# A change to a kernel

A Trainium2 kernel in raw Bass. Each change is traced through the code before it is run; then its result is given, and at the end why.

## The inputs

From the reference program:

~~~python
kernel_name = 'mk_hybrid_d1_jaxref_r8_098fc5'
~~~

The reference program's inputs, by name, type and shape:

~~~text
L0_attn_a_x: float32 [2, 1024, 128]
L0_attn_a_w_in: float32 [384, 128]
L0_attn_a_kernel_offsets: float32 [16, 16]
L0_attn_a_kernel_amplitudes: float32 [16, 16]
L0_attn_a_kernel_sharpness: float32 [16, 16]
L0_attn_b_W_in: float32 [128, 772]
L0_attn_b_conv_w: float32 [4, 512]
L0_attn_b_conv_b: float32 [512]
L0_attn_b_dt_bias: float32 [4]
L0_attn_b_A_log: float32 [4]
L0_attn_b_D: float32 [4]
L0_attn_b_norm_w: float32 [256]
L0_attn_b_W_out: float32 [256, 128]
L0_ffn_router_w: float32 [64, 128]
L0_ffn_correction_bias: float32 [64]
L0_ffn_up_w: float32 [64, 128, 64]
L0_ffn_down_w: float32 [64, 64, 128]
L0_ffn_shared_up_w: float32 [128, 256]
L0_ffn_shared_down_w: float32 [256, 128]
~~~

## The kernel

This version passes the check below. Parts that the changes do not touch are left out, as marked.

~~~python
import math
import struct
from contextlib import ExitStack
import concourse.bass as bass
from concourse import mybir
ALU = mybir.AluOpType
ACT = mybir.ActivationFunctionType
AX_X = mybir.AxisListType.X
F32 = mybir.dt.float32
BF16 = mybir.dt.bfloat16
F16 = mybir.dt.float16
F32R = mybir.dt.float32r
# ... lines 13 to 56 left out
    m.after = m.sb("after", [P, P])
# ... lines 58 to 196 left out
class Router:
# ... lines 198 to 201 left out
    def load(self, eng, router_w, correction_bias):
        eng.dma_start(self.rw[:], router_w).then_inc(self.rw_in, 16)
        eng.dma_start(self.cbias[:], correction_bias.rearrange("(a e) -> a e", a=1).broadcast_to([P, E_ALL])
                      ).then_inc(self.cbias_in, 16)
class FfnHead:
    def __init__(self, m, tag, b, tiles, router, xh, xl, c_rows, banks, plan, entry=None, spare=False):
        self.m, self.b, self.t, self.router, self.plan, self.spare = m, b, tiles, router, plan, spare
# ... lines 209 to 211 left out
        self.before = None
# ... lines 213 to 228 left out
    def tensor_program(self, pe):
        m, nc, t, at, router = self.m, self.m.nc, self.t, self.plan, self.router
# ... lines 231 to 237 left out
        for k in range(HT // 2):
            yield at.logits[k]
            if k == 0:
                pe.wait_ge(self.xnT_ready, QH)
                if self.before is None:
                    pe.wait_ge(router.rw_in, 16)
                    nc.tensor.transpose(self.c_bank[:, 0:E_ALL], router.rw[:], m.ident[0:E_ALL, 0:E_ALL]
                                        ).then_inc(router.turned, 1)
                    pe.wait_ge(router.ready, 1)
            for tile in (2 * k, 2 * k + 1):
                last = nc.tensor.matmul(self.logit_bank[:, tile * E_ALL:(tile + 1) * E_ALL],
                                        t.xnT[:, tile * P:(tile + 1) * P], router.rwT[:], start=True, stop=True)
# ... lines 250 to 285 left out
    def vector_program(self, v):
        nc, t, at, router = self.m.nc, self.t, self.plan, self.router
# ... lines 288 to 311 left out
        if self.before is None:
            v.wait_ge(router.turned, 1)
            nc.vector.tensor_copy(router.rwT[:], self.c_bank[:, 0:E_ALL]).then_inc(router.ready, 1)
# ... lines 315 to 323 left out
        if self.before is None:
            v.wait_ge(router.cbias_in, 16)
# ... lines 326 to 330 left out
        ch.link(tt(sfc, score, router.cbias[:].unsqueeze(1).broadcast_to([P, HT, E_ALL]), ALU.add))
# ... lines 332 to 415 left out
def moe_ffn(m, tag, router_w, correction_bias, c_rows, first_done=False, out=None):
    nc = m.nc
    with ExitStack() as stage:
# ... lines 419 to 432 left out
        router = Router(m, sb, tag)
# ... lines 434 to 436 left out
        heads = [None if first_done and b == 0 else
                 FfnHead(m, tag, b, tiles, router, xh[b][:], xl[b][:], c_rows, banks, AMONG_UNITS) for b in range(HALVES)]
# ... lines 439 to 564 left out
        with nc.Block() as block:
            @block.sync
            def _(sp):
# ... lines 568 to 573 left out
                router.load(sp, router_w, correction_bias)
# ... lines 575 to 593 left out
BATCH = 2
L = T // BATCH
LT = L // P
# ... lines 597 to 611 left out
PHASE_PAIRS = 16
PHASES = 2 * ITERS
AHEAD = 22
TURN_FIRST_AFTER = PHASE_PAIRS + 1
# ... lines 616 to 621 left out
def step_columns(s, u):
    lh, mb = s // LT, LT - 1 - s % LT
    return lh * BANK - mb * P - u * HALF + L - HALF
class Pair:
    def __init__(self, n):
        self.n, self.phase, p = n, n // PHASE_PAIRS, n % PHASE_PAIRS
        self.it, self.lh = self.phase // 2, self.phase % 2
        self.b, self.g = self.it % BATCH, self.it // BATCH
        self.hp, self.lbq, self.mh = p // 8, p % 8 // 2, p % 2
        self.lb = self.lh * (LT // 2) + self.lbq
        self.last = p == PHASE_PAIRS - 1
def pairs_of_step(S):
    return [n for n in (AHEAD + 2 * S, AHEAD + 2 * S + 1) if n < PHASE_PAIRS * PHASES]
# ... lines 635 to 645 left out
        for S in range(ALL_STEPS):
# ... lines 647 to 669 left out
        self.cut = slice(t0, t0 + n)
# ... lines 671 to 709 left out
def attention(m, x, w_in, offsets, amplitudes, sharpness, up_w, down_w, shared_up_w, shared_down_w,
              router_w, correction_bias, c_rows, early):
    nc = m.nc
    with ExitStack() as stage:
        before = ExitStack()
# ... lines 715 to 717 left out
        def sb(name, shape, dt=F32):
            return m.sb(f"at_{name}", shape, dt, stage)
        def sem(name):
            return m.sem(f"at_{name}")
        kd = nc.dram_tensor("k_parts", [HEADS, QK_ROWS, T], BF16).ap()
        qd = nc.dram_tensor("q_parts", [HEADS, QK_ROWS, T], BF16).ap()
        bias_d = nc.dram_tensor("bias_rows", [2, HEADS, 2 * L], F16).ap()
        bias_lo, bias_hi = (bias_d[k] for k in range(2))
        s1 = m.ps("at_rows", [P, SLOTS, BANK], ctx=stage)
        s2 = m.ps("at_cols", [P, 2, 2, BANK], ctx=stage)
        pv = m.ps("at_pv", [P, BANK], ctx=stage)
        xn, xnT = pre("xn", [P, NT, D]), pre("xnT", [D, T])
        wraw, wT = pre("wraw", [P, 3, D]), pre("wT", [D, 3, D])
        HG = HEADS * KERNELS // P
        off, amp, shp = pre("off", [P, HG]), pre("amp", [P, HG]), pre("shp", [P, HG])
        gau = pre("gau", [P, HG, 2 * L])
        ramp_i = gau[:, 0, :].bitcast(mybir.dt.int32)
        amp_mask, amp_of = pre("amp_mask", [P, HG, 2 * HEADS]), pre("amp_of", [P, HG, 2 * HEADS])
        b_hi, b_lo = pre("b_hi", [P, BANK], F16), pre("b_lo", [P, BANK], F16)
        parts = pre("parts", [P, BATCH, 2, PIECES, L], BF16)
        norms = [RowNorm(m, f"at{b}", xn, b * LT, LT) for b in range(BATCH)]
        before.close()
        allot_weights(m)
        m.x0 = [m.sb(f"x0_{k}", [D, TH], F32R, early) for k in ("high", "low")]
        m.stage = stage
        v_nat = sb("v_nat", [P, NT, D])
        q_st = sb("q_stack", [P, BATCH, 2, 2, BANK], BF16)
        k_st = sb("k_stack", [P, BATCH, 2, L], BF16)
        vst = sb("v_stack", [P, BATCH, LT, G4, 32])
        two_ones, warm = sb("two_ones", [32, P]), sb("warm", [P, 1])
        t_col = sb("table_cols", [P, G4, COL_W], F16)
        t_max = sb("table_max", [P, G4, MAX_W], F16)
        prob = sb("prob", [P, 2, G4, BANK])
        ramp = t_max[:].rearrange("p h n -> p (h n)")[:, 0:4 * L].bitcast(F32)
        rest, whole = prob[:, 0, :, :], prob[:, 1, :, :]
        raw = sb("raw_weights", [P, 2, 2, WCOLS])
        mx = sb("maxima", [P, MAXIMA, 2])
        mtop = sb("mtop", [P, 3, MAXIMA])
        negm = sb("negm", [P, 2, PIECES, HP_MAXIMA], BF16)
        negT = sb("negT", [PIECES * MAXIMA, P], BF16)
        oT = sb("oT", [P, BANK])
        rden = sb("rden", [P, QT, G4])
        onorm = sb("onorm", [P, QT, G4, HD])
        w_loaded, small_loaded = sem("w_loaded"), sem("small_loaded")
        x_in = [sem(f"x_in{q}") for q in range(NQ)]
        turned, xnT_ready = sem("turned"), sem("xnT_ready")
        w_turned, w_ready = sem("w_turned"), sem("w_ready")
        ramp_made, square_ready, gauss_ready = sem("ramp_made"), sem("square_ready"), sem("gauss_ready")
        mask_made, amp_ready, signs = sem("mask_made"), sem("amp_ready"), sem("signs_ready")
        bias_ready, b_hi_ready, b_lo_ready = sem("bias_ready"), sem("b_hi_ready"), sem("b_lo_ready")
        b_hi_out, b_lo_out = sem("b_hi_out"), sem("b_lo_out")
        proj_done, proj_read = sem("proj_done"), sem("proj_read")
        whole_ready, rest_ready = sem("whole_ready"), sem("rest_ready")
        high_first, high_ready = sem("high_first"), sem("high_ready")
        mid_ready, low_ready = sem("mid_ready"), sem("low_ready")
        stored = [sem("parts_out0"), sem("parts_out1")]
        v_done, v_copied = sem("v_done"), sem("v_copied")
        ones_made, ones_in = sem("ones_made"), sem("ones_in")
        vst_preset, v_ready = sem("vst_preset"), sem("v_ready")
        rest_out = sem("parts_out_rest")
        stack_in = [sem("stack_in_even"), sem("stack_in_odd")]
        max_tab_in = [sem(f"max_tab_in{hp}") for hp in range(2)]
        tab_in = [sem(f"tab_in{c}") for c in range(CHUNKS)]
        fills, slots_free = sem("slots_filled"), sem("slots_free")
        m_order, negm_ready = sem("m_order"), sem("negm_ready")
        max_in = [sem("max_in_low"), sem("max_in_high")]
        cols_ready, exp_done, pv_done = sem("cols_ready"), sem("exp_done"), sem("pv_done")
        oT_ready, o_order, x_added = sem("oT_ready"), sem("o_order"), sem("x_added")
        stats_taken = sem("stats_taken")
        raw_in = [sem("raw_in_even"), sem("raw_in_odd")]
        raw_high, raw_low = sem("raw_high"), sem("raw_low")
        slots = Slots()
        router = Router(m, sb, "at")
        tiles = HeadTiles(sb, v_nat[:, 0:HT, :], v_nat[:, HT:NT, :].rearrange("p t d -> p (t d)"),
                          [raw[:, i, j, :].rearrange("p (t e) -> p t e", e=E_ALL) for i in range(2) for j in range(2)])
        free = [s1[:, k, :] for k in slots.others]
        entry = {"var": (stats_taken, LT), "rows": (v_ready, ITERS), "turn": (slots_free, slots.pairs_over),
                 "score": (raw_low, 2 * len(WEIGHT_STEPS))}
        head = FfnHead(m, "f1", 0, tiles, router, m.x0[0][:], m.x0[1][:], c_rows, (free, free[1], free[0]),
                       AMONG_STEPS, entry, spare=True)
# ... lines 798 to 803 stand in the diff
        def proj_bank(n):
            return s2[:, n % 4 // 2, n % 2, :]
        def v_bank(g):
            return pv[:] if g == 0 else proj_bank(g - 1)
        def part(n, piece):
            q = n // 2
            return parts[:, q // 2, n % 2, piece, q % 2 * BANK:(q % 2 + 1) * BANK]
        def takes(s, c):
            return step_columns(s, 1) < (c + 1) * CW and step_columns(s, 0) + BANK > c * CW
        chunk_ends = [max(s for s in range(STEPS) if takes(s, c)) for c in range(CHUNKS)]
        chunk_starts = [min(s for s in range(STEPS) if takes(s, c)) for c in range(CHUNKS)]
        def store_piece(eng, b, kind, piece, cut, out):
            at = [r for r, term in enumerate(TERMS) if term[1 - kind] == piece]
            step = at[1] - at[0] if len(at) > 1 else 1
            rows = (kd, qd)[kind][:, :, b * L:(b + 1) * L].rearrange("h (d r) l -> (h d) r l", d=HD)
            src = parts[cut, b, kind, piece, :].unsqueeze(1).broadcast_to([cut.stop - cut.start, len(at), L])
            eng.dma_start(rows[cut, at[0]:at[-1] + 1:step, :], src).then_inc(out, 16)
        def store_bias(eng, to, b_rows, out, c):
            eng.dma_start(to[:, c * BANK:(c + 1) * BANK], b_rows[32 * c:32 * c + HEADS, :]).then_inc(out, 16)
        def toeplitz(row, h0, nh, parts, c0, n):
            a = row[h0:h0 + nh, c0:c0 + n]
            return bass.AP(tensor=a.tensor, offset=a.offset, ap=[[1, parts], [2 * L, nh], [1, n]])
        def load_max_tables(eng, g, hp):
            for h in (2 * hp, 2 * hp + 1):
                eng.dma_start(t_max[:, h:h + 1, :],
                              toeplitz(bias_hi, G4 * g + h, 1, P, 0, MAX_W)).then_inc(max_tab_in[hp], 16)
        def load_table(eng, g, c):
            for r, row in ((0, bias_hi), (HALF, bias_lo)):
                eng.dma_start(t_col[r:r + HALF, :, c * CW:(c + 1) * CW],
                              toeplitz(row, G4 * g, G4, HALF, c * CW, CW)).then_inc(tab_in[c], 16)
        def load_q(eng, g, b, lh):
            for j in range(2):
                c0 = b * L + lh * BANK
                eng.dma_start(q_st[HALF * j:HALF * j + QK_ROWS, b, lh, :, :],
                              qd[G4 * g + j:G4 * g + G4:2, :, c0:c0 + BANK].rearrange("h r l -> r h l")
                              ).then_inc(stack_in[b], 16)
        def send_maxima(eng, phase, halves=(0, 1)):
            eng.wait_ge(slots_free, slots.end["maxima", phase])
            b, lh = phase // 2 % 2, phase % 2
            for j in halves:
                r = HALF * j + QK_ROWS
                n = PIECES * HP_MAXIMA
                eng.dma_start(q_st[r:r + PIECES, b, lh, :, :].rearrange("p h (t l) -> p (h t) l", l=P),
                              negT[j * n:(j + 1) * n, :]).then_inc(max_in[lh], 16)
        def load_k(eng, g, b, c0, n):
            for j in range(2):
                eng.dma_start(k_st[HALF * j:HALF * j + QK_ROWS, b, :, c0:c0 + n],
                              kd[G4 * g + j:G4 * g + G4:2, :, b * L + c0:b * L + c0 + n].rearrange("h r l -> r h l")
                              ).then_inc(stack_in[b], 16)
        def load_weights(eng, k):
            up, down = raw[:, k % 2, 0, :], raw[:, k % 2, 1, :]
            if k == 0:
                eng.dma_start(up[:, 0:SHARED * P], shared_up_w).then_inc(raw_in[0], 16)
                eng.dma_start(down[:, 0:SHARED * P].rearrange("p (s d) -> p s d", s=SHARED),
                              shared_down_w.rearrange("(s p) d -> p s d", p=P)).then_inc(raw_in[0], 16)
                return
            e = 2 * WPAIRS * (k - 1)
            eng.dma_start(up.rearrange("p (e i) -> p e i", i=HID),
                          up_w[e:e + 2 * WPAIRS].rearrange("e d i -> d e i")).then_inc(raw_in[k % 2], 16)
            eng.dma_start(down.rearrange("p (n d) -> p n d", d=D),
                          down_w[e:e + 2 * WPAIRS].rearrange("(n a) i d -> (a i) n d", a=2)).then_inc(raw_in[k % 2], 16)
        def weight_cut(k):
            return slice(0, SHARED) if k == 0 else slice(SHARED + WPAIRS * (k - 1), SHARED + WPAIRS * k)
        with nc.Block() as block:
            @block.sync
            def _(sp):
                rows = x.rearrange("b (q t p) d -> (b q) p t d", p=P, t=QT)
                for q in range(NQ):
                    sp.dma_start(m.x[:, QT * q:QT * (q + 1), :], rows[q]).then_inc(x_in[q], 16)
                pieces = list(enumerate((high_ready, mid_ready, low_ready)))
                sp.wait_ge(high_first, 2)
                for piece, ready in pieces:
                    sp.wait_ge(ready, 4 if piece else 2)
                    for kind in range(2):
                        store_piece(sp, 0, kind, piece, slice(0, G4 * HD), stored[0])
                    if piece == 0:
                        sp.wait_ge(b_hi_ready, 1)
                        for c in range(2, 4):
# ... lines 882 to 893 stand in the diff
                sp.wait_ge(ones_made, 1)
                for j in range(2):
                    r = HALF * j + QK_ROWS
                    sp.dma_start(k_st[r:r + PIECES].rearrange("p b h l -> p (b h l)").bitcast(F32)
                                 .rearrange("p (n c) -> p n c", c=P),
                                 two_ones[0:PIECES, :].unsqueeze(1).broadcast_to([PIECES, BATCH * L // P, P])
                                 ).then_inc(ones_in, 16)
                sp.wait_ge(b_hi_out, 64)
                sp.wait_ge(b_lo_out, 64)
                for c in range(CHUNKS):
                    load_table(sp, 0, c)
                for piece, ready in pieces:
# ... lines 906 to 911 stand in the diff
                for lh in range(2):
                    load_q(sp, 0, 1, lh)
                sp.wait_ge(rest_out, 16 * STORES)
                for S in range(ALL_STEPS):
                    it, s = S // STEPS, S % STEPS
                    b, g = it % BATCH, it // BATCH
                    more = g + 1 < HEAD_GROUPS
                    if phase_turned_in(S) is not None:
                        send_maxima(sp, phase_turned_in(S))
                    if S in WEIGHT_STEPS:
                        k = WEIGHT_STEPS.index(S)
                        if k >= 2:
                            sp.wait_ge(raw_low, 2 * (k - 1))
                        load_weights(sp, k)
                    if more:
                        for p in map(Pair, pairs_of_step(S)):
                            if p.b == 1 and p.lh == 1 and p.lbq == LT // 2 - 1 and p.mh == 1:
                                sp.wait_ge(slots_free, slots.end["pair", p.n])
                                load_max_tables(sp, g + 1, p.hp)
                        if b == 1 and s in chunk_ends:
                            sp.wait_ge(cols_ready, 2 * (S + 1))
                            for c in range(CHUNKS):
                                if chunk_ends[c] == s:
                                    load_table(sp, g + 1, c)
                        if s in (LT - 1, LT + 3, STEPS - 1):
                            sp.wait_ge(cols_ready, 2 * (S + 1))
                            if s == LT - 1:
                                load_q(sp, g + 1, b, 0)
                            elif s == LT + 3:
                                load_k(sp, g + 1, b, BANK, BANK)
                            else:
                                load_k(sp, g + 1, b, 0, BANK)
                                load_q(sp, g + 1, b, 1)
                head.sync_program(sp)
            def pool_program(pool):
                tt = nc.gpsimd.tensor_tensor
                nc.gpsimd.iota(ramp_i, [[1, 2 * L]], base=1 - L, channel_multiplier=0).then_inc(ramp_made, 1)
                constants_first(m, pool)
                nc.gpsimd.memset(amp_mask[:], 1.0).then_inc(mask_made, 1)
                pool.wait_ge(mask_made, 1)
                nc.gpsimd.affine_select(out=amp_mask[:], in_=amp_mask[:], compare_op=ALU.is_ge, fill=0.0, base=0,
                                        pattern=[[P, HG], [-KERNELS, 2 * HEADS]], channel_multiplier=1).then_inc(mask_made, 1)
                pool.wait_ge(mask_made, 2)
                nc.gpsimd.affine_select(out=amp_mask[:], in_=amp_mask[:], compare_op=ALU.is_ge, fill=0.0,
                                        base=KERNELS - 1, pattern=[[-P, HG], [KERNELS, 2 * HEADS]],
                                        channel_multiplier=-1).then_inc(mask_made, 1)
                nc.gpsimd.memset(two_ones[:], TWO_ONES).then_inc(ones_made, 1)
                def low_part(n):
                    pool.wait_ge(mid_ready, n + 1)
                    tt(part(n, 2), rest[:, n % 4, :], part(n, 1), ALU.subtract).then_inc(low_ready, 1)
                for n in range(KINDS // 2):
                    low_part(n)
                constants_turn(m, pool)
                nc.gpsimd.memset(vst[:, :, :, :, HD:HD + 1], 1.0).then_inc(vst_preset, 1)
                nc.gpsimd.memset(vst[:, :, :, :, HD + 1:32], 0.0).then_inc(vst_preset, 1)
                for n in range(KINDS // 2, KINDS):
                    pool.wait_ge(high_ready, n - 1)
                    tt(whole[:, n % 4, :], whole[:, n % 4, :], part(n, 0), ALU.subtract).then_inc(rest_ready, 1)
                    pool.wait_ge(rest_ready, n - 3)
                    nc.gpsimd.tensor_copy(part(n, 1), whole[:, n % 4, :]).then_inc(mid_ready, 1)
                    pool.wait_ge(mid_ready, n + 1)
                    tt(part(n, 2), whole[:, n % 4, :], part(n, 1), ALU.subtract).then_inc(low_ready, 1)
                def take_v(it):
                    b, c0 = it % BATCH, it // BATCH * G4 * HD
                    nc.gpsimd.tensor_copy(
                        vst[:, b, :, :, 0:HD],
                        v_nat[:, b * LT:(b + 1) * LT, c0:c0 + G4 * HD].rearrange("p t (h d) -> p t h d", h=G4)
                    ).then_inc(v_ready, 1)
                pool.wait_ge(v_copied, NQ)
                pool.wait_ge(vst_preset, 2)
                for it in range(BATCH):
                    take_v(it)
                constants_rest(m, pool)
                def split_weights(k):
                    cut, n = weight_cut(k), P * (SHARED if k == 0 else WPAIRS)
                    if k == 0:
                        pool.wait_ge(exp_done, 1)
                        pool.wait_ge(stored[1], 16 * STORES)
                        pool.wait_ge(b_lo_out, 64)
                    pool.wait_ge(raw_in[k % 2], 32 * (k // 2 + 1))
                    for a, (high, low) in enumerate(((m.wu_h, m.wu_l), (m.wd_h, m.wd_l))):
                        src = raw[:, k % 2, a, 0:n].rearrange("p (n d) -> p n d", d=P)
                        nc.gpsimd.tensor_copy(high[:, cut, :], src).then_inc(raw_high, 1)
                        pool.wait_ge(raw_high, 2 * k + a + 1)
                        tt(low[:, cut, :], src, high[:, cut, :].bitcast(F32), ALU.subtract).then_inc(raw_low, 1)
                for S in range(ALL_STEPS):
                    if S % STEPS == 0 and S >= STEPS and S // STEPS + 1 < ITERS:
                        pool.wait_ge(pv_done, S)
                        take_v(S // STEPS + 1)
                    if S - 2 in WEIGHT_STEPS:
                        split_weights(WEIGHT_STEPS.index(S - 2))
                    yield
            def tensor_program(pe):
                mm = nc.tensor.matmul
                pe.wait_ge(w_loaded, 16)
                pe.wait_ge(m.ident_made, 1)
                for a in range(3):
                    last = nc.tensor.transpose(pv[:, a * P:(a + 1) * P], wraw[:, a, :], m.ident[:])
                last.then_inc(w_turned, 1)
                def turn_rows(q):
                    pe.wait_ge(norms[q // 2].norm, QT * (q % 2 + 1))
                    for k in range(QT):
                        last = nc.tensor.transpose(s1[:, q % 2, k * P:(k + 1) * P], xn[:, QT * q + k, :], m.ident[:])
                    last.then_inc(turned, 1)
                def project(n):
                    pe.wait_ge(xnT_ready, n // 2 + 1)
                    mm(proj_bank(n), wT[:, (0, 2)[n % 2], :], xnT[:, n // 2 * BANK:(n // 2 + 1) * BANK],
                       start=True, stop=True).then_inc(proj_done, 1)
                turn_rows(0)
                turn_rows(1)
                pe.wait_ge(w_ready, 2)
                for n in range(KINDS // 2):
                    project(n)
                pe.wait_ge(amp_ready, 1)
                pe.wait_ge(gauss_ready, HG)
                for g in range(HG):
                    for c in range(4):
                        last = mm(s1[32 * c:32 * (c + 1), 2, :], amp_of[:, g, :], gau[:, g, c * BANK:(c + 1) * BANK],
                                  start=(g == 0), stop=(g == HG - 1))
                last.then_inc(bias_ready, 1)
                turn_rows(2)
                turn_rows(3)
                def second_batch():
                    for n in range(KINDS // 2, KINDS):
                        pe.wait_ge(proj_read, n - 3)
                        project(n)
                    yield
                    for g in range(NQ):
                        if g:
                            pe.wait_ge(high_ready, KINDS // 2 - 2 + g)
                        for k in range(QT):
                            t = g * QT + k
                            last = mm(v_bank(g)[:, k * P:(k + 1) * P], xnT[:, t * P:(t + 1) * P], wT[:, 1, :],
                                      start=True, stop=True)
                            if k % 2 == 1:
                                if k == QT - 1:
                                    last.then_inc(v_done, 1)
# ... lines 1049 to 1055 stand in the diff
                        if at + j >= SLOTS:
                            pe.wait_ge(slots_free, at + j + 1 - SLOTS)
                        mm(s1[:, (at + j) % SLOTS, :], q_st[r, p.b, p.lh, p.hp, p.lbq * P:(p.lbq + 1) * P],
                           k_st[r, p.b, p.hp, p.mh * BANK:(p.mh + 1) * BANK], start=True, stop=True).then_inc(fills, 1)
                def turn_maxima(phase):
                    at = slots.start["maxima", phase]
                    pe.wait_ge(negm_ready, phase + 1)
                    pe.wait_ge(slots_free, at + 1 - SLOTS)
                    slot = s1[:, at % SLOTS, :].bitcast(BF16)
                    nc.tensor.transpose(slot[0:PIECES * MAXIMA, 0:P], negm[:].rearrange("p j a n -> p (j a n)"),
                                        m.identb[:]).then_inc(fills, 1)
                def turn_outputs(phase):
                    bank, freed = slots.out(phase)
                    pe.wait_ge(oT_ready, phase + 1)
                    pe.wait_ge(slots_free, freed)
                    for t in range(QT):
                        last = mm(s1[:, bank, t * OUT_COLS:(t + 1) * OUT_COLS], oT[:, t * P:(t + 1) * P],
                                  m.pick[:].rearrange("p h e -> p (h e)"), start=True, stop=True)
                    last.then_inc(fills, 1)
                def scores(S, hp):
                    it, s = S // STEPS, S % STEPS
                    b, lh, mb = it % BATCH, s // LT, LT - 1 - s % LT
                    if S > 0:
                        pe.wait_ge(exp_done, 2 * (S - 1) + hp + 1)
                    for j in range(2):
                        r = slice(HALF * j, HALF * j + QK_ROWS + PIECES)
                        mm(s2[:, hp, j, :], k_st[r, b, hp, mb * P:(mb + 1) * P],
                           q_st[r, b, lh, hp, :], start=True, stop=False)
                def biases(S, hp):
                    for j in range(2):
                        for u in range(2):
                            c = step_columns(S % STEPS, u)
                            last = mm(s2[u * HALF:(u + 1) * HALF, hp, j, :], m.flip_sum[:],
                                      t_col[:, 2 * hp + j, c:c + BANK], start=False, stop=True)
                    last.then_inc(cols_ready, 1)
                def products(S):
                    it, s = S // STEPS, S % STEPS
                    pe.wait_ge(exp_done, 2 * S + 2)
                    if s == 0:
                        pe.wait_ge(v_ready, it + 1)
                    if s % LT == 0 and S > 0:
                        pe.wait_ge(oT_ready, S // LT)
                    for h in range(G4):
                        last = mm(pv[32 * h:32 * h + 32, :], vst[:, it % 2, LT - 1 - s % LT, h, :], prob[:, S % 2, h, :],
                                  start=(s % LT == 0), stop=(s % LT == LT - 1))
                    last.then_inc(pv_done, 1)
                pe.wait_ge(xnT_ready, NQ)
                pe.wait_ge(b_lo_ready, 1)
                more = second_batch()
                next(more)
                for n in range(AHEAD):
                    rows_pair(n)
                    if n:
                        next(more, None)
                    if n + 1 == TURN_FIRST_AFTER:
                        pe.wait_ge(m.turn_made, TURN_MADE)
                        turn_maxima(0)
                for _ in more:
                    pass
                pe.wait_ge(v_copied, NQ)
                pe.wait_ge(high_ready, KINDS - 2)
                pe.wait_ge(ones_in, 32)
                for S in range(ALL_STEPS):
                    it, s = S // STEPS, S % STEPS
                    pairs = pairs_of_step(S)
                    if phase_out_in(S) is not None:
                        turn_outputs(phase_out_in(S))
                    for n in pairs[:1]:
                        rows_pair(n)
                    if s % LT == 0:
                        pe.wait_ge(max_in[s // LT], 32 * (it + 1))
                    if pairs:
                        for hp in range(2):
                            scores(S, hp)
                        if phase_turned_in(S) is not None:
                            turn_maxima(phase_turned_in(S))
                        if it % BATCH == 0:
                            for c in range(CHUNKS):
                                if chunk_starts[c] == s:
                                    pe.wait_ge(tab_in[c], 32 * (it // BATCH + 1))
                        for hp in range(2):
                            biases(S, hp)
                        for n in pairs[1:]:
                            rows_pair(n)
                    else:
                        for hp in range(2):
                            scores(S, hp)
                            biases(S, hp)
                            if hp == 0 and phase_turned_in(S) is not None:
                                turn_maxima(phase_turned_in(S))
                    if S > 0:
                        products(S - 1)
                    yield
                products(ALL_STEPS - 1)
                turn_outputs(PHASES - 1)
            def scalar_program(a):
                act = nc.scalar.activation
                for t, src in ((off, offsets), (shp, sharpness), (amp, amplitudes)):
                    a.dma_start(t[:], src.rearrange("(g h) k -> (h k) g", g=HG),
                                allow_slow_non_contiguous=True).then_inc(small_loaded, 16)
                a.dma_start(wraw[:], w_in.rearrange("(a e) d -> e a d", a=3)).then_inc(w_loaded, 16)
                def square(g):
                    act(gau[:, g, :], ramp[:], ACT.Square, bias=off[:, g:g + 1]).then_inc(square_ready, 1)
                def gaussian(g):
                    a.wait_ge(square_ready, g + 1)
                    act(gau[:, g, :], gau[:, g, :], ACT.Exp, scale=shp[:, g:g + 1]).then_inc(gauss_ready, 1)
                def high_part(n):
                    a.wait_ge(proj_done, n + 1)
                    nc.scalar.copy(part(n, 0), proj_bank(n)).then_inc(high_ready, 1)
                norms[0].scalar_root(a)
                a.wait_ge(signs, 3)
                square(0)
                a.wait_ge(w_turned, 1)
                nc.scalar.copy(wT[:, 0:2, :].rearrange("p a d -> p (a d)"), pv[:, 0:2 * D]).then_inc(w_ready, 1)
                nc.scalar.mul(wT[:, 2, :], pv[:, 2 * D:3 * D], 1.0 / math.sqrt(HD)).then_inc(w_ready, 1)
                square(1)
                for g in range(HG):
                    gaussian(g)
                    high_part(2 + g)
                a.wait_ge(bias_ready, 1)
                nc.scalar.copy(b_hi[:], s1[:, 2, :]).then_inc(b_hi_ready, 1)
                a.wait_ge(b_hi_ready, 1)
                for c in range(2):
# ... lines 1179 to 1186 stand in the diff
                    nc.scalar.copy(part(n, 0), proj_bank(n)).then_inc(high_ready, 1)
                for g in range(NQ):
                    a.wait_ge(v_done, g + 1)
                    nc.scalar.copy(v_nat[:, g * QT:(g + 1) * QT, :].rearrange("p t d -> p (t d)"), v_bank(g)).then_inc(v_copied, 1)
                act(warm[:], m.ident[:, 0:1], ACT.Exp)
                send_maxima(a, 0, (0,))
                a.wait_ge(low_ready, KINDS)
                def take_outputs(phase):
                    a.wait_ge(pv_done, LT * (phase + 1))
                    if phase:
                        a.wait_ge(fills, slots.end["out", phase - 1])
                    nc.scalar.copy(oT[:], pv[:]).then_inc(oT_ready, 1)
                for S in range(ALL_STEPS):
                    if S % LT == 1 and S > 1:
                        take_outputs(S // LT - 1)
                    for hp in range(2):
                        a.wait_ge(cols_ready, 2 * S + hp + 1)
                        if S >= 2:
                            a.wait_ge(pv_done, S - 1)
                        act(prob[:, S % 2, 2 * hp:2 * hp + 2, :], s2[:, hp, :, :], ACT.Exp).then_inc(exp_done, 1)
                    yield
                take_outputs(PHASES - 1)
            def vector_program(v):
                tt, ts, stt = nc.vector.tensor_tensor, nc.vector.tensor_scalar, nc.vector.scalar_tensor_tensor
                v.wait_ge(ramp_made, 1)
                nc.vector.tensor_copy(ramp[:], ramp_i).then_inc(signs, 1)
                for q in range(2):
                    norms[0].vector_stats(v, x_in, q)
                norms[0].vector_variance(v, LT)
                v.wait_ge(small_loaded, 48)
                ts(off[:], off[:], -1.0, None, ALU.mult).then_inc(signs, 1)
                stt(out=shp[:], in0=shp[:], scalar=-1.0, in1=shp[:], op0=ALU.mult, op1=ALU.min).then_inc(signs, 1)
                norms[0].vector_scale(v)
                norms[0].vector_rows(v, 0, LT)
                def rows_turned(q):
                    v.wait_ge(turned, q + 1)
                    nc.vector.tensor_copy(xnT[:, q * BANK:(q + 1) * BANK], s1[:, q % 2, :]).then_inc(xnT_ready, 1)
                rows_turned(0)
                rows_turned(1)
                v.wait_ge(mask_made, 3)
                tt(amp_of[:], amp_mask[:], amp[:].unsqueeze(2).broadcast_to([P, HG, 2 * HEADS]), ALU.mult).then_inc(amp_ready, 1)
                for n in range(KINDS // 2):
                    if n < 2:
                        v.wait_ge(proj_done, n + 1)
                        nc.vector.tensor_copy(part(n, 0), proj_bank(n)).then_inc(high_first, 1)
                        v.wait_ge(high_first, n + 1)
                    else:
                        v.wait_ge(high_ready, n - 1)
                    tt(rest[:, n, :], proj_bank(n), part(n, 0), ALU.subtract).then_inc(proj_read, 1)
                    v.wait_ge(proj_read, n + 1)
                    nc.vector.tensor_copy(part(n, 1), rest[:, n, :]).then_inc(mid_ready, 1)
                    if n == 1:
                        for q in range(2, NQ):
                            norms[1].vector_stats(v, x_in, q)
                v.wait_ge(b_hi_ready, 1)
                tt(b_lo[:], s1[:, 2, :], b_hi[:], ALU.subtract).then_inc(b_lo_ready, 1)
                norms[1].vector_variance(v, LT)
                norms[1].vector_scale(v)
                norms[1].vector_rows(v, LT, LT)
                rows_turned(2)
                rows_turned(3)
                ch = Chain(v, m_order)
                def pair_maxima(n):
                    p, at = Pair(n), slots.start["pair", n]
                    if p.b == 0 and p.lh == 0 and p.lbq == 0 and p.mh == 0:
                        v.wait_ge(max_tab_in[p.hp], 32 * (p.g + 1))
                    c = p.lb * P - p.mh * BANK + L - BANK
                    for j in range(2):
                        slot = s1[:, (at + j) % SLOTS, :]
                        v.wait_ge(fills, at + j + 1)
                        nc.vector.tensor_tensor_reduce(
                            out=slot, in0=slot, in1=t_max[:, 2 * p.hp + j, c:c + BANK][:, ::-1], scale=1.0,
                            scalar=-3.0e38, op0=ALU.add, op1=ALU.max,
                            accum_out=mx[:, j * HP_MAXIMA + p.hp * LT // 2 + p.lbq, p.mh:p.mh + 1]).then_inc(slots_free, 1)
                    if p.last:
                        negate_maxima(p.phase, slots.end["pair", n])
                def negate_maxima(phase, freed):
                    v.wait_ge(slots_free, freed)
                    def piece(k):
                        return negm[:, :, k, :]
# ... lines 1267 to 1280 left out
                def add_outputs(phase):
                    it, lh = phase // 2, phase % 2
                    c0, t0 = it // BATCH * G4 * HD, it % BATCH * LT + lh * QT
# ... lines 1284 to 1727 left out
def hybrid_block(nc, x, w_in, offsets, amplitudes, sharpness, W_in, conv_w, conv_b, dt_bias, A_log, D_skip,
                 norm_w, W_out, router_w, correction_bias, up_w, down_w, shared_up_w, shared_down_w, out):
    with ExitStack() as ctx:
# ... lines 1731 to 1736 left out
        attention(m, x, w_in, offsets, amplitudes, sharpness, up_w, down_w, shared_up_w, shared_down_w,
                  router_w, correction_bias, rows[0], early)
        m.end_stage()
        moe_ffn(m, "f1", router_w, correction_bias, rows[0], first_done=True)
# ... lines 1741 to 1744 left out
        to = out.rearrange("b (q t p) d -> (b q) p t d", p=P, t=QT)
        moe_ffn(m, "f2", router_w, correction_bias, rows[1], out=[to[q] for q in range(NQ)])
# ... lines 1747 to 1769 left out
~~~

## The check

Each version is built for the chip and then run in the instruction-level simulator with its race detector on. The run must end, and the outputs must be finite and agree with the reference within bounds. A version can fail by a data race, a semaphore race, a deadlock, NaN or inf, wrong values, a read of memory that it has not written, or a refusal by the build. The simulator fills memory that was never written with NaN and refuses most reads of bytes that still belong to an earlier tile. The race detector takes semaphore waits and drains, with what follows from them, as order. Queue order serves between TensorE's matmuls and transposes, except in the row-tile case below; on another engine it does not order a compute instruction's write after an earlier compute instruction's read, whatever the distance. It also counts as data races, when nothing orders them, two engines on one PSUM bank and 32-partition quadrant, reads included; two matmuls from different row tiles of one tiling mode into one bank and quadrant; and two Pool instructions in which different Q7 cores both read or both write the same 16 partitions, the cores being counted from each operand's start partition. A wait on an engine's compute instruction covers its earlier compute instructions. Most reads of SBUF or PSUM bytes last written under another tensor's name are refused, padding included.

## Change 1, to the kernel above

~~~diff
--- before.py
+++ after.py
@@ -798,6 +798,7 @@
         KINDS = 2 * NQ
         STORES = 2 * PIECES
         FIRST_STACK = 16 * 6
+        FIRST_HALF_STACK = 16 * 4
         MORE_STACK = 16 * 8
         def stack_count(g):
             return FIRST_STACK + MORE_STACK * g
@@ -882,12 +883,15 @@
                             store_bias(sp, bias_hi, b_hi, b_hi_out, c)
                 sp.wait_ge(stored[0], 16 * STORES)
                 load_k(sp, 0, 0, 0, L)
-                for lh in range(2):
-                    load_q(sp, 0, 0, lh)
-                router.load(sp, router_w, correction_bias)
+                load_q(sp, 0, 0, 0)
+                sp.wait_ge(stack_in[0], FIRST_HALF_STACK)
+                sp.wait_ge(b_hi_out, 64)
+                load_max_tables(sp, 0, 1)
+                load_q(sp, 0, 0, 1)
                 sp.wait_ge(b_lo_ready, 1)
                 for c in range(4):
                     store_bias(sp, bias_lo, b_lo, b_lo_out, c)
+                sp.wait_ge(max_tab_in[1], 32)
                 for piece, _ in pieces:
                     for kind in range(2):
                         store_piece(sp, 0, kind, piece, slice(G4 * HD, P), rest_out)
@@ -906,6 +910,7 @@
                     sp.wait_ge(ready, 8 if piece else 6)
                     for kind in range(2):
                         store_piece(sp, 1, kind, piece, slice(0, P), stored[1])
+                router.load(sp, router_w, correction_bias)
                 send_maxima(sp, 0, (1,))
                 sp.wait_ge(stored[1], 16 * STORES)
                 load_k(sp, 0, 1, 0, L)
@@ -1049,7 +1054,9 @@
                                 yield
                 def rows_pair(n):
                     p, at = Pair(n), slots.start["pair", n]
-                    if n % (2 * PHASE_PAIRS) == 0:
+                    if n == 0:
+                        pe.wait_ge(stack_in[0], FIRST_HALF_STACK)
+                    elif n == PHASE_PAIRS or n % (2 * PHASE_PAIRS) == 0:
                         pe.wait_ge(stack_in[p.b], stack_count(p.g))
                     for j in range(2):
                         r = slice(HALF * j, HALF * j + QK_ROWS)
@@ -1179,8 +1186,7 @@
                     store_bias(a, bias_hi, b_hi, b_hi_out, c)
                 norms[1].scalar_root(a)
                 a.wait_ge(b_hi_out, 64)
-                for hp in range(2):
-                    load_max_tables(a, 0, hp)
+                load_max_tables(a, 0, 0)
                 for n in range(KINDS // 2, KINDS):
                     a.wait_ge(proj_done, n + 1)
                     nc.scalar.copy(whole[:, n % 4, :], proj_bank(n)).then_inc(whole_ready, 1)
~~~

### Trace

1. The diff, hunk by hunk.
 - Constants: adds `FIRST_HALF_STACK = 16 * 4`.
 - SP, first part: `load_q(sp, 0, 0, 0)`, a wait on `stack_in[0]`, a wait on `b_hi_out`, `load_max_tables(sp, 0, 1)`, then `load_q(sp, 0, 0, 1)`. `router.load` leaves this place. After the `bias_lo` stores there is a wait on `max_tab_in[1]`. Touched: `q_st`, `t_max`, DRAM `bias_hi`.
 - SP, later: `router.load` now follows the batch 1 stores. Touched: `router.rw`, `router.cbias`.
 - PE `rows_pair`: pair 0 waits 64 on `stack_in[0]`; pair 16 gains a wait.
 - ACT: loads only half 0 of `t_max`.

2. Counts on `stack_in[0]`. `load_k(sp, 0, 0, 0, L)` loops `j in range(2)` and adds 32. Each `load_q` adds 32. K and q for lh=0 give 64; q for lh=1 gives 96, which equals `FIRST_STACK = 16 * 6`. Could 64 be met by a mixture, with part of lh=1 landed and part of K missing? SP runs `sp.wait_ge(stack_in[0], FIRST_HALF_STACK)` before issuing lh=1, so at 64 exactly the first four DMAs exist. The Trainium skill warns that DMAs in flight on one semaphore can fill each other's counts; this SP wait removes that case. Closed.

3. What PE reads after 64. For n=0..15, `phase = n // 16 = 0`, so it=0, b=0, lh=0. The stationary operand is `q_st[r, 0, 0, p.hp, ...]` and the moving one `k_st[r, 0, p.hp, ...]`, with `r = slice(HALF * j, HALF * j + QK_ROWS)`. Those q bytes come from `load_q(sp, 0, 0, 0)`, and both hp slices of K from the one `load_k`. The DMA for lh=1 writes `q_st[..., 0, 1, ...]`, which is disjoint from every read of pairs 0 to 15. No read of unwritten bytes.

4. Pair 16 and onward. At n=16: phase 1, it=0, lh=1, b=0, g=0, so PE waits `stack_in[0] >= 96`. At n=32: phase 2, it=1, b=1, g=0; `stack_in[1]` needs 96, made by `load_k(sp, 0, 1, 0, L)` and two `load_q`. At n=64: it=2, b=0, g=1, needing 96+128=224. In the step loop the loads for b are `load_q` 0, `load_k` BANK, `load_k` 0, `load_q` 1: 4×32=128. n=48 has no wait, but 96 at n=32 already covered lh=1 of batch 1. Do `scores` read lh=1 before the 96? `for n in range(AHEAD)` with `AHEAD = 22` runs pair 16 before step 0, so the 96 is taken earlier on the PE queue. Closed. The next increments of `stack_in[0]` follow `cols_ready` waits in the step loop, hence come after PE's 96 wait.

5. `b_hi_out` on SP. Stores c=2,3 are SP's, already issued; c=0,1 are ACT's, issued in `for c in range(2)` after `b_hi_ready`. Total 4×16=64, so the wait means all of `bias_hi` landed. Could SP wait for something that waits for SP? ACT's path to those stores needs `signs`, `w_turned`, `bias_ready`. PE reaches `bias_ready` after `project(0..3)`, `amp_ready` and `gauss_ready`; none uses the stacks, tables or router. The x loads that feed the norms are issued first on SP. No cycle.

6. `t_max` half 1 against `ramp`. `ramp` is a view of the first 4·L half-words of `t_max`, so with `MAX_W` near 1920 and L=1024 (`MAX_W` itself stands in left-out lines) it may run into row h=2, which SP now writes. Does a `square` read still run? The chain is `square_ready` → `gaussian` (`a.wait_ge(square_ready, g + 1)`) → `gauss_ready` → PE `pe.wait_ge(gauss_ready, HG)` → `bias_ready` → ACT copy to `b_hi` → `b_hi_ready` → ACT's DMA → `b_hi_out`. The wait at 64 carries that whole chain, and the vector write of `ramp` stands in front through `a.wait_ge(signs, 3)`. Ordered.

7. A subtler loss: the ACT load came after `norms[1].scalar_root(a)`, which may wait on Vector. Does `t_max` share bytes with a `pre` tensor that Vector still reads, such as `b_hi` in `tt(b_lo[:], s1[:, 2, :], b_hi[:], ...)`? The tensors made by `pre` end at `before.close()`, and the weights, `x0`, `v_nat` and the rest are laid out afterwards. The body of `pre` and the address allocator are in left-out lines. The printed evidence is that Pool waits on `stored[1]` and `b_lo_out` before the first weight split, so the reuse is by the weights; `ramp` lives in `t_max` while `gau`, `off` and `wraw` are live. Also, `v_nat`, allocated before `t_max`, is filled by ACT with no wait on `stored[1]`, so it cannot lie on `parts`. Nothing printed places `t_max` on `b_hi`; this remains a small uncertainty.

8. Consumers of half 1. `pair_maxima(8)` has hp=1, lbq=0, mh=0 and does `v.wait_ge(max_tab_in[1], 32)`. `load_max_tables(sp, 0, 1)` loops h in (2, 3), each adding 16, so 32 means both rows. ACT's remaining call writes rows 0 and 1 and gives 32 on `max_tab_in[0]`, taken at n=0. The two engines write disjoint rows and use separate semaphores. The g+1 reload on SP follows `slots_free` at the end of the pair, so increments to 64 come after both waits at 32. SP's own new wait at 32 can complete, being on its own DMAs.

9. DRAM overlap. `load_q(sp, 0, 0, 1)` reads heads 0 to 3 of batch 0; the `rest_out` stores write rows from `G4 * HD` on, which are other heads. `sp.wait_ge(stored[0], 16 * STORES)` still precedes all reads. Nothing here lost an order.

10. `router.load` moved later. PE reads `router.rw` after `pe.wait_ge(router.rw_in, 16)` and Vector reads `cbias` after `v.wait_ge(router.cbias_in, 16)`, so the data cannot be read early. Deadlock is the question. To reach the new place, SP needs `ones_made`, `b_hi_out`, `b_lo_out`, and counts 6 and 8 of `high_ready`, `mid_ready`, `low_ready`. ACT makes `high_ready` from projections 4 to 7; Pool makes the mid and low parts. PE's projections 4 to 7 need `proj_read` 1 to 4, from Vector's first-half loop, and `xnT_ready`, from `rows_turned`. All come before PE's first `yield` in the step loop, where head work can be interleaved. `send_maxima(sp, 0, (1,))`, which waits on Vector, stands after `router.load`, so a head waiting on the router cannot hold the load back.

11. Weighing. No count disagrees, and each new wait has a producer independent of SP's later work. The riskiest new access is SP's write of `t_max` rows 2 and 3 over the old `ramp`, closed by `sp.wait_ge(b_hi_out, 64)` in front of it. The early PE read of the half stack is closed by SP's own wait at 64. What remains is only the unseen layout of step 7. The forecast is a pass.

Verdict before the run: it passes the check (chance of passing: 88 in 100).

### Result

The version passed the check.

## Why change 1 passed

A near version failed with a data race:

~~~text
RaceCondition: Single-core race (core 0)
READ(bias_rows) without proper synchronization with prior op WRITE(bias_rows) that updates at_b_hi_out to 32, but this READ only waited on at_b_hi_out >= 16. Both are SDMA packets (numbered per (queue, engine) ring, over the whole run, in the order their producers registered them): prior is packets on HWDGE queue of Activation (qActDynamicHW) engines 0,1,2,3,4,5,6,7,8,9,10,11,12,13,14,15 (#4 on engine 0); current is packets on HWDGE queue of SP (qSPDynamicHW) engines 0,1,2,3,4,5,6,7,8,9,10,11,12,13,14,15 (#16 on engine 0): different DMA queues, and nothing but a waited semaphore orders packets [cut]
[cut]
~~~

From that version to this one:

~~~diff
--- before.py
+++ after.py
@@ -886,4 +886,5 @@
                 load_q(sp, 0, 0, 0)
                 sp.wait_ge(stack_in[0], FIRST_HALF_STACK)
+                sp.wait_ge(b_hi_out, 64)
                 load_max_tables(sp, 0, 1)
                 load_q(sp, 0, 0, 1)
~~~

The riskiest place is the moved load of `t_max` rows 2 and 3. `load_max_tables(sp, 0, 1)` reads DRAM `bias_hi`, which four `store_bias` DMAs fill: ACT issues chunks 0 and 1, SP issues chunks 2 and 3, each adding 16 to `b_hi_out`. Before the change ACT issued this load behind its own `a.wait_ge(b_hi_out, 64)`. That wait orders ACT only, so the load on SP needs one of its own: `sp.wait_ge(b_hi_out, 64)`, where 64 = 4 × 16 and so covers both queues' stores.

The near version lacks that line alone. Its message names a READ of `bias_rows` on the SP queue against a WRITE of `bias_rows` on the Activation queue that updates `at_b_hi_out` to 32. The read is likely the moved load and the write likely one of ACT's two stores. The preceding wait on `stack_in[0]` counts only SP's K and q loads, and `b_hi_ready` shows that the SBUF row exists, not that its stores landed.

The deciding rule is in the message ("nothing but a waited semaphore orders packets") and agrees with the Trainium skill's page on DMA: a DMA that reads what an earlier one wrote must wait for that one's full completion count.

On a chip. No chip run of this version is shown, and a pass in the simulator leaves that open.

The trace in hindsight. The forecast was right. Step 5 decided it: it counted ACT's two stores and SP's two to 4×16=64 and found no cycle through the new wait. The near version's run shows what that wait prevents, though the trace's last step ranked the overwrite of the old `ramp` as riskiest; step 6 closed that by the same line.

Step 7 rested on the left-out body of `pre` and the unseen layout, and step 6 on an estimate of `MAX_W`. The pass removes the doubt about `t_max` on `b_hi` for the simulator only.

To carry over. When a DMA load moves to another engine's queue, list the waits that stood before it on the old queue and check that the new queue has, itself or through a chain of waits, each one that orders what the load reads or overwrites, at the full count of every store that fills the source.
